# A change to a kernel

A Trainium2 kernel in raw Bass. Each change is traced through the code before it is run; then its result is given, and at the end why.

## The inputs

The reference program's inputs, by name, type and shape:

~~~text
L0_attn_x: float32 [8, 512, 128]
L0_attn_W_attn: float32 [128, 384]
L0_attn_W_proj: float32 [128, 128]
L0_ffn_router_w: float32 [128, 8]
L0_ffn_w1: float32 [8, 128, 512]
L0_ffn_w2: float32 [8, 512, 128]
L0_c: float32 [8, 128]
L0_wmod: float32 [128, 768]
L1_attn_w_in: float32 [128, 384]
L1_attn_w_gate: float32 [128, 256]
L1_attn_b_gate: float32 [256]
L1_attn_amplitudes: float32 [16, 21]
L1_attn_sharpness: float32 [16, 21]
L1_attn_offsets: float32 [16, 21]
L1_ffn_g1: float32 [128]
L1_ffn_Wq: float32 [128, 128]
L1_ffn_Wdkv: float32 [128, 64]
L1_ffn_Wuk: float32 [64, 128]
L1_ffn_Wuv: float32 [64, 128]
L1_ffn_Wo: float32 [128, 128]
L1_ffn_g2: float32 [128]
L1_ffn_gate_w: float32 [128, 8]
L1_ffn_w1: float32 [8, 128, 256]
L1_ffn_w2: float32 [8, 256, 128]
L1_c: float32 [8, 128]
L1_wmod: float32 [128, 768]
~~~

## The kernel

This version passes the check below. Parts that the changes do not touch are left out, as marked.

~~~python
import concourse.bass as bass
from concourse import mybir
from contextlib import ExitStack
from dataclasses import dataclass
FP32 = mybir.dt.float32
BF16 = mybir.dt.bfloat16
INT32 = mybir.dt.int32
ALU = mybir.AluOpType
ACT = mybir.ActivationFunctionType
AX = mybir.AxisListType
P = 128
B = 8
T = 512
TT = T // P
C = 128
# ... lines 16 to 22 left out
E = 8
CAP = B * T // E
F0 = 512
F1 = 256
# ... lines 27 to 35 left out
class Chain:
    def __init__(self, eng, sem, base=0, links=0, turn=None):
        self.eng, self.sem, self.base, self.links, self.turn, self.n = eng, sem, base, links, turn, 0
    def link(self, ins, passed=None):
# ... lines 40 to 43 left out
        elif passed is None:
            self.eng.wait_ge(self.sem, self.turn * self.links + (self.base + self.n))
        else:
            wait_apart(self.eng, self.sem, self.turn * self.links + (self.base + self.n), passed)
# ... lines 48 to 54 left out
def adaln_kernel(nc, L0_attn_x, L0_attn_W_attn, L0_attn_W_proj, L0_ffn_router_w, L0_ffn_w1, L0_ffn_w2,
# ... lines 56 to 59 left out
    bias_dram = nc.dram_tensor("bias_dram", (H, 2 * T), FP32, kind="Internal").ap()
    slots_in = nc.dram_tensor("slots_in", (E * CAP, C), FP32, kind="Internal").ap()
    slots_out = nc.dram_tensor("slots_out", (E * CAP, C), FP32, kind="Internal").ap()
# ... lines 63 to 67 left out
    placed_dram = [nc.dram_tensor(f"placed_dram{g}", (2 * P * PAIRS_OF[g], C), FP32, kind="Internal").ap() for g in range(len(GROUPS))]
    table_dram = nc.dram_tensor("table_dram", (E, P, 2 * F1), FP32, kind="Internal").ap()
    ctx = ExitStack()
    with ctx:
        def sb(name, shape, dt=FP32, where=ctx):
            return where.enter_context(nc.sbuf_tensor(name, shape, dt))
        def sem(name):
            return ctx.enter_context(nc.semaphore(name))
# ... lines 76 to 119 left out
    for name, k, at in PRODUCTS:
# ... lines 121 to 125 left out
def product_slots():
    slots, freed, count = {}, {}, {True: 0, False: 0}
# ... lines 128 to 137 left out
def layer0_phase(nc, sb_, sem, ps, x_sb, ident, half, mod_col, mods_dram, bias_dram, gate_keep, slot_all, slots_in,
                 parts_dram, marks_dram, x, W_attn, W_proj, router_w, c0, wmod0, c1, wmod1, amplitudes, sharpness, offsets):
    local = ExitStack()
    with local:
        def sb(name, shape, dt=FP32):
            return sb_(name, shape, dt, local)
# ... lines 144 to 181 left out
        X = sb("X", [P, PAIRS, NL])
# ... lines 183 to 196 left out
        first = sb("first", [P, TT, E])
        top = sb("top", [P, TT])
        onehot = sb("onehot", [P, TT, E])
        before = sb("before", [P, TT + 1, E])
        count = sb("count", [P, TT, E])
        pos1 = sb("pos1", [P, TT])
        keep = sb("keep", [P, TT])
        slot = sb("slot", [P, TT])
# ... lines 205 to 305 left out
        def spread(sp, dst, dram, s, w, sem_):
            for n in range(3):
                src = [[H * w, HD], [0, 3] if s == 0 else [C * w, 3], [1, H * w]]
                at = (3 * s + (n if s == 0 else 0)) * C * w
                sp.dma_start(dst[3 * HD * n:3 * HD * (n + 1), s].rearrange("r h t -> r (h t)"),
                             bass.AP(dram.tensor, at, src)).then_inc(sem_, 16)
# ... lines 312 to 314 left out
        with nc.Block() as block:
            @block.sync
            def _(sp):
                def load_x(b):
# ... lines 319 to 375 left out
            def _(pool):
# ... lines 377 to 461 left out
            def _(act):
# ... lines 463 to 467 left out
                def evacuate(name, b, k):
# ... lines 469 to 473 left out
                    if name == "bT":
                        nc.scalar.copy(bias_hr[:, k * T:(k + 1) * T], src[0:H]).then_inc(freed_act, 1)
# ... lines 476 to 523 left out
                for m in steps:
                    for what in products(m - 1):
                        evacuate(*what)
                    for b in range(B):
# ... lines 528 to 535 left out
                        if off in (8, 12):
# ... lines 537 to 540 left out
                            nc.scalar.copy(NvT[:, i % 2], ps[:, NV_BANK, i % 2 * P:(i % 2 + 1) * P]).then_inc(nv_moved, 1)
# ... lines 542 to 564 left out
            def _(pe):
# ... lines 566 to 738 left out
            def _(dve):
# ... lines 740 to 907 left out
                def tail(b, off):
# ... lines 909 to 956 left out
                    if off == 2 * PHASES + 4:
# ... lines 958 to 971 left out
                        nc.vector.tensor_copy(slot_all[:, b * TT:(b + 1) * TT], slot[:]).then_inc(slot_ready, 1)
                for m in steps:
                    b, p = divmod(m, PHASES)
                    if 0 <= b < B:
                        n, r = divmod(p, 3)
                        for f in range(2):
# ... lines 978 to 987 left out
                            dst, by, shift, ready = ((X, -1.0, eye7, x_ready), (X, -1.0, eye15, x_ready),
# ... lines 989 to 1019 left out
def expert_programs(nc, sb_, sem, ps, ident, strips, bias_dram, slots_in, slots_out, experts_stored, strips_loaded, w1, w2):
    local = ExitStack()
    with local:
        def sb(name, shape, dt=FP32):
            return sb_(name, shape, dt, local)
# ... lines 1025 to 1052 left out
    def gpsimd(pool):
        pool.wait_ge(expert_loaded[5], 48)
        for h in range(STRIP_HEADS):
            src = bass.AP(bias_dram.tensor, h * 2 * T, [[1, P], [1, STRIP]])
# ... lines 1057 to 1066 left out
    def tensor(pe):
        def turn(e):
# ... lines 1069 to 1074 left out
        def hidden(e):
# ... lines 1076 to 1090 left out
        turn(0)
        for e in range(E):
            hidden(e)
            if e + 1 < E:
                turn(e + 1)
# ... lines 1096 to 1113 left out
TILES = H * TT
FT1 = F1 // P
# ... lines 1116 to 1118 left out
BIAS = B * TILES
ALL = BIAS + LATE
ORDERED = [(a, m - a * LATE) for m in range(ALL) for a in range(2) if 0 <= m - a * LATE < BIAS]
NUMBER = {what: n for n, what in enumerate(ORDERED)}
PRE_OF = {b - 1: b for b in range(1, B)}
MID_OF = {b + 1: b for b in range(B)}
PARTS = [(0, 0), (0, 1)] + [p for b in range(2, B) for p in ((0, b), (1, b - 2))] + [(1, B - 2), (1, B - 1)]
PART_NO = {p: n for n, p in enumerate(PARTS)}
# ... lines 1127 to 1133 stand in the diff
HALVES = 2
def more(a, b):
    return 4 if a == 1 and b >= CAUSAL_B else 0
# ... lines 1137 to 1139 left out
    return begin(a, c) + (T_LAG, B_LAG)[a] + more(a, c // TILES)
def values_step(a, u):
    return begin(a, 4 * u) + (V_AT, W_AT)[a] + more(a, u // 16)
# ... lines 1143 to 1149 stand in the diff
MIXED_STAGES = dict(wo=1, add=3, square=5, var=8, power=9, scale=15, turn=17, logits=19, top0=21, top1=25, both=25, gap=27, count=28,
                    place=37, gates=37, scatter=38, plan=(50, 52, 54, 56, 58), fold=41)
LATE_STAGES = dict(wo=2, add=5, square=7, var=9, power=10, scale=11, turn=14, logits=17, top0=20, top1=22, both=24, gap=25, count=27,
                   place=30, gates=30, scatter=31, plan=(32, 33, 34, 35, 36), fold=38)
SCATTER_EVERY = {0: 2, 1: 2, 2: 2, 3: 2, 4: 4, 5: 1}
DENSE_STAGES = dict(wo=1, add=3, square=4, power=5, scale=7, turn=10, logits=12, top0=15, top1=16, gap=18,
                    combine=20, first=18, each=6, second=2, tanh=1, mul=2, ye=9, half=2, sum=2)
LAST_STAGES = dict(wo=0, add=1, square=2, power=3, scale=4, turn=5, logits=7, top0=9, top1=9, gap=10,
                   combine=11, first=8, each=2, second=0, tanh=1, mul=1, ye=3, half=0, sum=2)
GROUP_OF = {b: g for g, batches in enumerate(GROUPS) for b in batches}
REGION = [T * len(batches) for batches in GROUPS]
REGION_BASE = [E * sum(REGION[:g]) for g in range(len(GROUPS))]
# ... lines 1162 to 1176 stand in the diff
def routing(b):
    return MIXED_STAGES if b < ROUTED - 2 else LATE_STAGES
def router_steps(b):
# ... lines 1180 to 1182 left out
def hidden_at(b, e, f):
    p = dense(b)
    return p["first"] + p["each"] * e + p["second"] * f
def ye_at(b, e, u):
    p = dense(b)
    return p["first"] + p["each"] * e + p["ye"] + p["half"] * u
def sum_at(b, e, u):
    return ye_at(b, e, u) + dense(b)["sum"]
def dense_done(b):
    return sum_at(b, E - 1, HALVES - 1) + 1
STEPS = MOE_START[B - 1] + dense_done(B - 1) + 1
XY_BUFS, QUADS, E_BUFS, VW = 4, 2, 3, HD + 2
# ... lines 1195 to 1198 left out
LOADED_BEFORE = 48
# ... lines 1200 to 1205 left out
def tiles_at(m):
    return [(a, m - a * LATE) for a in range(2) if 0 <= m - a * LATE < BIAS]
def tiles_until(m):
    return min(m + 1, BIAS) + max(0, min(m + 1 - LATE, BIAS))
def router_at(m):
    return [(b, m - MOE_START[b]) for b in range(ROUTED) if 0 <= m - MOE_START[b] <= router_steps(b)]
def scatter_at(m):
    found = []
    for b in range(ROUTED):
        part, off = divmod(m - MOE_START[b] - routing(b)["scatter"], SCATTER_EVERY[b])
        if off == 0 and 0 <= part < 2 * TT:
            found.append((b, part))
    return found
def gather_at(m):
    found = []
    for b, (first, every) in COMBINE.items():
        part, off = divmod(m - first, every)
        if off == 0 and 0 <= part < 2 * TT:
            found.append((b, part))
# ... lines 1225 to 1227 left out
def pairs_at(m, stage):
    return [n for n, (_, at) in enumerate(BLOCK_PAIRS) if at + PAIR_STAGES[stage] == m]
def combine_at(m, stage):
    return [b for b in COMBINE if combine_step(b, stage) == m]
def plans_before(m):
    return sum(MOE_START[batches[-1]] + routing(batches[-1])["plan"][-1] < m for batches in GROUPS)
# ... lines 1234 to 1237 left out
def stack_loads():
# ... lines 1239 to 1241 left out
    for m, a, k in sorted(steps):
        n = stack_buffer(a, k)
        past = used.setdefault(n, [])
        found[a, k] = m, n, len(past) + 1, past[-1] if past else None
        past.append((a, k))
        if a == 1:
            maxima[k] = sum(x == 1 for x, _ in past)
    return found, maxima
STACK_LOADS, MAXIMA = stack_loads()
MADE_AT = [(-1, ("xp", 0))] + [(TILES * s + 11, ("xp", b)) for s, b in PRE_OF.items()] + [
    (TILES * s + 43, ("xm", b)) for s, b in MID_OF.items()] + [(MOE_START[b] + routing(b)["scale"], ("xf", b)) for b in range(ROUTED)] + [
    (MOE_START[b] + dense(b)["scale"], ("xf", b)) for b in DENSE]
TOKENS_MADE = {what: n for n, (_, what) in enumerate(sorted(MADE_AT))}
VARIANCE_AT = [(-1, (0, 0))] + [(TILES * s + 9, (0, b)) for s, b in PRE_OF.items()] + [
# ... lines 1256 to 1264 left out
def turns():
    at = {m: [] for m in range(-1, STEPS)}
# ... lines 1267 to 1287 left out
    for n, (_, first) in enumerate(BLOCK_PAIRS):
# ... lines 1289 to 1291 left out
TURNS_AT = turns()
# ... lines 1293 to 1297 left out
def turn_places():
    banks, used = {}, {}
    holds = {3: (-9, None), 4: (-9, None), SIDE2: (-9, None)}
    for m in range(-1, STEPS):
        hidden = pairs_at(m, "hidden") if m >= 0 else []
        free = (3, 4) if hidden or m >= MOE_START[DENSE[0]] + DENSE_STAGES["first"] - 1 else (3, 4, SIDE2)
        todo = sorted(TURNS_AT[m], key=lambda what: what[0] != "T")
        for what in [w for w in todo if w[0] == "T"] + hidden + [w for w in todo if w[0] != "T"]:
            if what in hidden:
                used["hidden", what] = holds[SIDE2][1]
                holds[SIDE2] = m + 3, ("hidden", what)
# ... lines 1309 to 1314 left out
def values_at(m):
    return [(a, u) for a in range(2) for u in range(max(0, (m - a * LATE) // 4 - 10), min(BIAS // 4, (m - a * LATE) // 4 + 1))
            if values_step(a, u) == m]
VALUES = [what for m in range(STEPS) for what in values_at(m)]
UNIT = {what: n for n, what in enumerate(VALUES)}
OUTS = sorted([(a, k) for a in range(2) for k in range(4 * B)], key=lambda what: out_step(*what))
OUT = {what: n for n, what in enumerate(OUTS)}
def outs_at(m, later=0):
    return [what for what in OUTS if out_step(*what) + later == m]
# ... lines 1324 to 1332 left out
def layer1_phase(nc, sb_, sem, ps, x_sb, ident, half, mod_col, mods_dram, bias_dram, parts_dram, gate_keep,
                 slot_all, slots_in, slots_out, rows_dram, placed_dram, table_dram, ex_w1, ex_w2, w_in, w_gate, b_gate, g1, Wq, Wdkv, Wuk, Wuv, Wo, g2, gate_w, w1, w2, out):
    local = ExitStack()
    with local:
        def sb(name, shape, dt=FP32):
            return sb_(name, shape, dt, local)
# ... lines 1339 to 1370 left out
        experts = expert_programs(nc, sb_, sem, ps, ident, strips, bias_dram, slots_in, slots_out, experts_stored,
# ... lines 1372 to 1379 left out
        XY = sb("l1_XY", [P, XY_BUFS, T])
# ... lines 1381 to 1383 left out
        max_rows = sb("max_rows", [3 * GROUP, 2, P], BF16)
        PT = sb("PT", [P, QUADS, 4, TT, P])
        spare = PT[:].rearrange("p a j k q -> p (a j k q)")
# ... lines 1387 to 1398 stand in the diff
        parts = sb("l1_parts", [P, 2, 3, T], BF16)
        gated = sb("l1_gated", [P, TT, 2 * C])
        latT = gated[0:LAT].rearrange("p t c -> p (t c)")[:, 0:T]
# ... lines 1402 to 1456 left out
        moved = sem("moved")
# ... lines 1458 to 1465 left out
        rows_cleared = sem("rows_cleared")
        x_folded = sem("x_folded")
        both_ready = sem("both_ready")
# ... lines 1469 to 1481 stand in the diff
        table_stored = l1_loaded
        hid_ready = sem("hid_ready")
        hid_tanh = sem("hid_tanh")
# ... lines 1485 to 1493 left out
        def hidden_bank(b, e, f):
            return SIDE + f if b < B - 1 else (2 + FT1 * e + f) % 3
# ... lines 1496 to 1503 left out
        def wait_turned(eng, what):
            eng.wait_ge(turned, SLOT[what] + 1)
        def wait_moved(eng, what):
            eng.wait_ge(moved, SLOT[what] + 1)
        with nc.Block() as block:
            @block.sync
            def _(sp):
                sync_loads, sync_stores = experts.sync
# ... lines 1512 to 1529 left out
                def moe_row(b):
                    if b == B - 1:
                        sp.wait_ge(x_done, X_DONE.index(b - 1) + 1)
                    elif b:
# ... lines 1534 to 1539 left out
                def store_parts(a, b):
                    n = PART_NO[a, b]
                    for k in range(2):
                        sp.wait_ge(parts_ready, 2 * n + k + 1)
                        if b >= 2 and k == 0:
                            for g in range(G):
                                _, buffer, count, _ = STACK_LOADS[a, 4 * (b - 2) + g]
                                sp.wait_ge(stacked[buffer], 96 * count)
                        sp.dma_start(parts_dram[a, b % 2, k].rearrange("n p t -> p n t"), parts[:, k]).then_inc(parts_stored, 16)
                    sp.wait_ge(parts_stored, 32 * n + 32)
                def stack_up(a, k):
                    b = k // 4
                    _, buffer, count, before = STACK_LOADS[a, k]
                    if before is not None and before[0] == 0:
                        sp.wait_ge(scores_ready, NUMBER[0, before[1] * GROUP + GROUP - 1] + 1)
                    elif before is not None:
                        wait_turned(sp, ("T", (1, before[1] * GROUP + GROUP - 1)))
                    for r in range(2):
                        for n in range(3):
                            rows = [[H * T, HD], [0, 3] if r == 0 else [C * T, 3], [1, 4 * T]]
                            at = (2 * a + b % 2) * 6 * C * T + (3 * r + (n if r == 0 else 0)) * C * T + head_group(a, k) * 4 * T
                            sp.dma_start(stack[3 * HD * n:3 * HD * (n + 1), r, 4 * buffer:4 * (buffer + 1), :].rearrange("r h t -> r (h t)"),
                                         bass.AP(parts_dram.tensor, at, rows)).then_inc(stacked[buffer], 16)
                def next_strips(b, g):
# ... lines 1564 to 1568 left out
                    src = bass.AP(bias_dram.tensor, hg * 4 * 2 * T, [[1, P], [2 * T, 4], [1, STRIP]])
# ... lines 1570 to 1579 left out
                def store_table():
                    sp.dma_start(table_dram[:, :, 0:F1], w1).then_inc(table_stored, 16)
                    for f in range(FT1):
                        sp.dma_start(table_dram[:, :, F1 + f * C:F1 + (f + 1) * C], w2[:, f * P:(f + 1) * P, :]).then_inc(table_stored, 16)
                def stack_max(k):
                    n = stack_buffer(1, k)
                    wait_moved(sp, ("mx", k))
                    sp.dma_start(stack[STACK:STACK + 3, 0, 4 * n:4 * (n + 1), :].rearrange("n h (q c) -> n (h q) c", c=P),
                                  max_rows[:, k % 2, :]).then_inc(max_stacked[n], 16)
# ... lines 1589 to 1595 stand in the diff
                def load_block_rows(n):
                    g, i = BLOCK_PAIRS[n][0], PAIR_IN_GROUP[n]
                    if i == 0:
                        sp.wait_ge(planned, g + 1)
                        sp.wait_ge(rows_scattered, 16 * 2 * TT * (GROUPS[g][-1] + 1))
                    if n >= X_BUFS:
                        wait_turned(sp, ("bx", n - X_BUFS))
# ... lines 1603 to 1624 stand in the diff
                def clear_rows(r):
                    if r >= REGION[0] // (4 * P):
                        sp.wait_ge(rows_cleared, 16 * r)
# ... lines 1628 to 1630 left out
                for m in range(STEPS):
# ... lines 1632 to 1637 left out
                    for name, k in TURNS_AT[m - 1]:
                        if name == "mx":
                            stack_max(k)
                        if name == "by":
# ... lines 1642 to 1651 stand in the diff
                        store_parts(1, mid)
                    for (a, k), load in STACK_LOADS.items():
                        if load[0] == m:
# ... lines 1655 to 1657 left out
                    if pre is not None and pre < B - 1 and i == 60:
                        pre_row(pre + 1)
                    if mid is not None and mid < B - 1 and i == 61:
# ... lines 1661 to 1675 left out
            def _(pool):
# ... lines 1677 to 1700 left out
                experts.gpsimd(pool)
                def gather(b, tiles):
# ... lines 1703 to 1706 left out
                    for t in tiles:
                        nc.gpsimd.indirect_dma_start(y0[:, t, :], None, slots_out,
                                                     bass.IndirectOffsetOnAxis(ap=slot_all[:, b * TT + t:b * TT + t + 1], axis=0),
# ... lines 1710 to 1713 left out
                def shift(c):
                    pool.wait_ge(shifted, NUMBER[0, c] + 1)
                    nc.gpsimd.tensor_scalar(XY[:, c % XY_BUFS], XY[:, c % XY_BUFS], -1.0, nmax[:, c % 8:c % 8 + 1],
# ... lines 1717 to 1727 left out
                def scatter(b, part):
                    g = GROUP_OF[b]
                    if part == 0:
                        pool.wait_ge(rows_chosen, b + 1)
                        if b == GROUPS[g][0]:
                            pool.wait_ge(rows_cleared, 16 * (sum(REGION[:g + 1]) // (4 * P)))
                    k, t = divmod(part, TT)
                    nc.gpsimd.indirect_dma_start(rows_dram.rearrange("n p c -> (n p) c"),
                                                 bass.IndirectOffsetOnAxis(ap=row_index[:, k, t:t + 1], axis=0),
                                                 xf[:, t, :], None, bounds_check=REGION_ROWS - 1,
                                                 oob_is_err=False).then_inc(rows_scattered, 16)
                def gather_placed(b, part):
# ... lines 1740 to 1746 stand in the diff
                    nc.gpsimd.indirect_dma_start(y_tok[:, k, t, :], None, placed_dram[g],
                                                 bass.IndirectOffsetOnAxis(ap=placed_index[:, b, k, t:t + 1], axis=0),
                                                 bounds_check=2 * P * PAIRS_OF[g] - 1, oob_is_err=False).then_inc(y_gathered, 16)
# ... lines 1750 to 1761 left out
                for m in range(STEPS):
                    s, i = divmod(m, TILES)
                    if 0 <= m - 1 < BIAS:
# ... lines 1765 to 1769 left out
                    if pre is not None and i == 10:
                        power(0, pre)
                    if pre is not None and pre < B - 1 and i - GATHER_AT in range(0, 4 * TT, 4):
                        gather(pre + 1, [(i - GATHER_AT) // 4])
                    if mid is not None and i == 32:
                        power(1, mid)
                    if mid is not None and i == 42:
                        power(2, mid)
                    for half_ in range(2):
                        if mid is not None and i == 19 + half_:
                            gate_sum(mid, half_)
                    for k in range(2):
                        if pre is not None and i == 25 + 4 * k:
                            last_part(k, 0, pre)
                        if mid is not None and i == 52 + 4 * k:
# ... lines 1785 to 1796 left out
            def _(act):
                experts.scalar(act)
# ... lines 1799 to 1803 left out
                def move(a, c):
                    _, q, j = tile_of(c)
# ... lines 1806 to 1809 left out
                    if a == 0:
                        nc.scalar.activation(PT[:, u % QUADS, j], src.rearrange("p (k q) -> p k q", q=P),
                                             ACT.Exp).then_inc(moved, 1)
                    else:
                        nc.scalar.activation(turned_keys(q)[:, j], src[:, 0:T - q * P], ACT.Exp).then_inc(moved, 1)
                def o_out(a, k):
# ... lines 1816 to 1818 left out
                    nc.scalar.copy(O_sb[:], ps[:, o_bank(a, k), :]).then_inc(o_evac, 1)
                def evacuate(name, k):
# ... lines 1821 to 1824 left out
                    if name == "mx":
                        if k >= 2:
                            act.wait_ge(max_stacked[stack_buffer(1, k - 2)], 16 * MAXIMA[k - 2])
                        nc.scalar.copy(max_rows[:, k % 2, :], src[0:3 * GROUP, 0:P]).then_inc(moved, 1)
                    if name == "O":
                        if OUT[k]:
                            act.wait_ge(otok_ready, OUT[k])
                        nc.scalar.copy(o_raw[:], src).then_inc(moved, 1)
                    if name == "turn":
# ... lines 1834 to 1836 left out
                        nc.scalar.copy(oT[:], src).then_inc(moved, 1)
                    if name in ("gate0", "gate1"):
                        half_ = gated[:, 0:2, :] if name == "gate0" else gated[:, 2:4, :]
                        nc.scalar.copy(half_, src.rearrange("p (t c) -> p t c", t=2)).then_inc(moved, 1)
                    if name == "xm":
                        nc.scalar.activation(hT[:], src, ACT.Copy, scale=g1_col[:]).then_inc(moved, 1)
                    if name == "xp":
                        nc.scalar.activation(hT[:], src, ACT.Identity, bias=mod_col[:, 1, 0, k:k + 1],
                                             scale=mod_col[:, 1, 1, k:k + 1]).then_inc(moved, 1)
                    if name == "xf":
                        nc.scalar.activation(fT[:], src, ACT.Copy, scale=g2_col[:]).then_inc(moved, 1)
                    if name in ("pq", "mq"):
                        past = PART_NO[(0 if name == "pq" else 1), k]
                        if past:
                            act.wait_ge(parts_ready, 2 * past)
                            act.wait_ge(parts_stored, 32 * past)
                        nc.scalar.activation(qk[:, 0, :], src, ACT.Copy, scale=float(HD) ** -0.5)
                        nc.scalar.activation(parts[:, 0, 0, :], src, ACT.Copy, scale=float(HD) ** -0.5).then_inc(moved, 1)
                    if name in ("pk", "mk"):
                        nc.scalar.copy(qk[:, 1, :], src)
                        nc.scalar.copy(parts[:, 1, 0, :], src).then_inc(moved, 1)
                    if name == "ml":
                        at = TILES * (k + 1) + 48
                        if plans_before(at):
                            act.wait_ge(planned, plans_before(at))
                        nc.scalar.copy(latT, src[0:LAT]).then_inc(moved, 1)
                    if name in ("pv", "mv"):
                        a = 0 if name == "pv" else 1
                        nc.scalar.copy(v_aug[a][k % 2][:, :, :, 0:HD], src.rearrange("p (t h d) -> p t h d", t=TT, h=H)).then_inc(moved, 1)
                    if name == "wo":
                        if k:
                            act.wait_ge(rows_scattered, 16 * 2 * TT * min(k, ROUTED))
                        nc.scalar.copy(xf[:], src.rearrange("p (t c) -> p t c", t=TT)).then_inc(moved, 1)
                    if name == "lg":
                        if k:
                            act.wait_ge(gap_ready, k)
                        nc.scalar.copy(logit[:], src[:, 0:TT * E].rearrange("p (t e) -> p t e", t=TT)).then_inc(moved, 1)
                    if name == "ct":
                        if k:
                            act.wait_ge(rows_chosen, k)
                        if k == GROUPS[GROUP_OF[k]][0] and GROUP_OF[k]:
                            act.wait_ge(planned, GROUP_OF[k])
                        n = TT + 1 if k == GROUPS[GROUP_OF[k]][-1] else TT
                        nc.scalar.copy(counts[:, 0:n], src[:, 0:n * E].rearrange("p (t e) -> p t e", t=n)).then_inc(moved, 1)
                    if name == "bx":
# ... lines 1882 to 1890 stand in the diff
                    act.dma_start(w2_e[:, n % E_BUFS], w2[e].rearrange("(f p) c -> p f c", p=P)).then_inc(experts_loaded[n % E_BUFS], 16)
                def first_experts():
                    act.wait_ge(o_ready, UNIT[0, BIAS // 4 - 1] + 1)
# ... lines 1894 to 1903 left out
                def block_exponent(n):
                    act.wait_ge(block_hid_ready, n + 1)
                    if n:
                        wait_turned(act, ("by", n - 1))
                    nc.scalar.activation(hid_b[:].rearrange("p i f s -> p (i f s)"), ps[:, SIDE2, :], ACT.Tanh,
                                         scale=0.5).then_inc(block_tanh, 1)
                def moe(b, i):
# ... lines 1911 to 1918 left out
                    for e in range(E):
                        n = DENSE.index(b) * E + e
                        for f in range(FT1):
                            if i == hidden_at(b, e, f) + p["tanh"]:
                                act.wait_ge(hid_ready, n * FT1 + f + 1)
# ... lines 1924 to 1927 left out
                for m in range(STEPS):
# ... lines 1929 to 1947 left out
                    for n in pairs_at(m, "tanh"):
                        block_exponent(n)
                    if m == BIAS + 20:
# ... lines 1951 to 1954 left out
            def _(pe):
                experts.tensor(pe)
                pe.wait_ge(l1_loaded, 16 * 11)
                pe.wait_ge(l1_pool, 18 + len(GROUPS))
                def scores(n):
                    a, c = ORDERED[n]
                    k, q, j = tile_of(c)
                    _, buffer, count, _ = STACK_LOADS[a, k]
                    h = 4 * buffer + j
                    if c % GROUP == 0:
                        pe.wait_ge(stacked[buffer], 96 * count)
# ... lines 1966 to 1970 left out
                def wait_freed(last):
                    if last is not None and last[0] == "hidden":
                        pe.wait_ge(block_hid_evac, last[1] + 1)
                    elif last is not None:
                        pe.wait_ge(moved, SLOT[last] + 1)
# ... lines 1976 to 2023 left out
                def turn(name, k):
# ... lines 2025 to 2036 left out
                    if name == "turn":
# ... lines 2038 to 2041 left out
                    if name in ("gate0", "gate1"):
                        if name == "gate0":
                            wait_moved(pe, ("turn", (0, k)))
# ... lines 2045 to 2066 left out
                    if name == "wo":
                        wait_moved(pe, ("turn", (1, k)))
# ... lines 2069 to 2075 left out
                        last = tokens_before(k, to)
                    if name == "bx":
                        pe.wait_ge(x_loaded[k % X_BUFS], 32 * (k // X_BUFS + 1))
                        for i in range(2):
# ... lines 2080 to 2090 stand in the diff
                    mine = GROUPS[GROUP_OF[b]].index(b)
                    to = ps[:, bank_, 0:TT * E].rearrange("p (t e) -> p t e", t=TT)
                    nc.tensor.matmul(to, upto[:], both[:, mine], start=True, stop=False)
                    for i in range(mine):
# ... lines 2095 to 2097 left out
                        last = nc.tensor.matmul(to[:, t + 1:TT], ones[:], bc(both[:, mine, t:t + 1, :], [P, TT - 1 - t, E]),
                                                start=False, stop=(t == TT - 2))
                    if b == GROUPS[GROUP_OF[b]][-1]:
                        last = nc.tensor.matmul(ps[:, bank_, TT * E:(TT + 1) * E], ones[:], counted[:], start=True, stop=True)
# ... lines 2102 to 2113 stand in the diff
                        n = DENSE.index(b) * E + e
                        for f in range(FT1):
                            if i == hidden_at(b, e, f):
                                if f == 0:
                                    pe.wait_ge(experts_loaded[n % E_BUFS], LOADED_BEFORE + (n // E_BUFS + 1) * 32)
                                if b == B - 1:
                                    if e == 0 and f == 0:
                                        wait_moved(pe, ("xf", b))
                                        pe.wait_ge(shifted, 2 * BIAS)
                                    elif e >= 1:
                                        pe.wait_ge(hid_evac, n * FT1 + f - 2)
                                elif e == 0 and f == 0:
                                    wait_moved(pe, ("xf", b))
                                    pe.wait_ge(o_evac, OUT[1, 4 * CAUSAL_B - 1] + 1)
                                elif e == 0:
                                    wait_freed(LAST_SIDE2)
                                elif e == 1:
                                    pe.wait_ge(hid_evac, (n - 1) * FT1 + f + 1)
# ... lines 2132 to 2135 left out
                        for u in range(HALVES):
                            if i == ye_at(b, e, u):
                                if u == 0:
                                    pe.wait_ge(hid_evac, (n + 1) * FT1)
                                if b < B - 1 and e < E - 1:
                                    pe.wait_ge(hid_evac, (n + 1) * FT1 + u + 1)
                                elif n:
                                    pe.wait_ge(ye_added, (n - 1) * HALVES + u + 1)
                                for t in (2 * u, 2 * u + 1):
                                    for f in range(FT1):
                                        last = nc.tensor.matmul(ps[:, SIDE + u, t * C:(t + 1) * C], hid[:, e % 2, f, t * P:(t + 1) * P],
                                                                w2_e[:, n % E_BUFS, f, :], start=(f == 0), stop=(f == FT1 - 1))
                                last.then_inc(ye_ready, 1)
                for what in TURNS_AT[-1]:
                    turn(*what)
                scores(0)
                scores(1)
                for m in range(STEPS):
                    ahead = list(range(tiles_until(m - 1) + 2, min(tiles_until(m) + 2, 2 * BIAS)))
                    first = [what for what in TURNS_AT[m] if what[0] == "T"]
                    for n in range(max(len(ahead), len(first))):
                        if n < len(first):
                            turn(*first[n])
                        if n < len(ahead):
                            scores(ahead[n])
                    for n in pairs_at(m, "hidden"):
                        block_hidden(n)
                    for what in TURNS_AT[m]:
                        if what[0] != "T":
                            turn(*what)
# ... lines 2166 to 2170 left out
            def _(dve):
                experts.vector(dve)
# ... lines 2173 to 2195 left out
                def shift(a, c):
# ... lines 2197 to 2207 left out
                    else:
                        if c % GROUP == 0 and k >= 2:
                            dve.wait_ge(max_split, k - 1)
                        first = T - P - q * P
# ... lines 2212 to 2216 left out
                def divide(a, k):
# ... lines 2218 to 2220 left out
                    if g == 0 and b:
                        wait_turned(dve, ("turn", (a, b - 1)))
# ... lines 2223 to 2286 left out
                def mid(b, i):
                    h = h_of(b)
                    if i == 23:
                        dve.wait_ge(sigmoid_ready, b + 1)
                        if 3 <= b:
                            dve.wait_ge(x_folded, min(b - 2, ROUTED))
# ... lines 2293 to 2376 left out
                def place(b):
# ... lines 2378 to 2389 left out
                def gate_pair(b):
                    dve.wait_ge(gap_exp, 2 * b + 2 if b < ROUTED else ROUTED + b + 1)
# ... lines 2392 to 2396 left out
                def plan_blocks(g, step):
                    count = 2 * PAIRS_OF[g]
# ... lines 2399 to 2433 left out
                    if step == 3:
                        linked()
                        link(nc.vector.tensor_reduce(block_at[:, 0:count], wide_b[:, 0:count], AX.X, ALU.add))
                        if g >= 2:
                            wait_turned(dve, ("by", sum(PAIRS_OF[:g - 1]) - 1))
# ... lines 2439 to 2444 left out
                    if step == 4:
# ... lines 2446 to 2454 left out
                        nc.vector.tensor_copy(placed_index[:, GROUPS[g][0]:GROUPS[g][0] + batches], placed[:, 0:batches]).then_inc(planned, 1)
# ... lines 2456 to 2501 left out
                def moe(b, i):
# ... lines 2503 to 2522 left out
                    for e in range(E):
                        n_ = DENSE.index(b) * E + e
                        for f in range(FT1):
                            if i == hidden_at(b, e, f) + p["mul"]:
                                dve.wait_ge(hid_tanh, n_ * FT1 + f + 1)
# ... lines 2528 to 2584 left out
def kernel(**inputs):
# ... lines 2586 to 2591 left out
    for name in _INS:
# ... lines 2593 to 2595 left out
        for first in _BY_WIDTH.get(name, ()):
# ... lines 2597 to 2599 left out
        args.append(nc.dram_tensor(f"in_{name}_dram", a.shape, _mybir.dt.from_np(a.dtype), kind="ExternalInput").ap())
    for i, (shape, dtype) in enumerate(_OUTS):
        dt = _mybir.dt.from_np(_np.dtype(dtype))
        args.append(nc.dram_tensor(f"out_{i}_dram", shape, dt, kind="ExternalOutput").ap())
# ... lines 2604 to 2606 left out
~~~

## The check

Each version is built for the chip and then run in the instruction-level simulator with its race detector on. The run must end, and the outputs must be finite and agree with the reference within bounds. A version can fail by a data race, a semaphore race, a deadlock, NaN or inf, wrong values, a read of memory that it has not written, or a refusal by the build. The simulator fills memory that was never written with NaN and refuses most reads of bytes that still belong to an earlier tile. The race detector takes semaphore waits and drains, with what follows from them, as order. Queue order serves between TensorE's matmuls and transposes, except in the row-tile case below; on another engine it does not order a compute instruction's write after an earlier compute instruction's read, whatever the distance. It also counts as data races, when nothing orders them, two engines on one PSUM bank and 32-partition quadrant, reads included; two matmuls from different row tiles of one tiling mode into one bank and quadrant; and two Pool instructions in which different Q7 cores both read or both write the same 16 partitions, the cores being counted from each operand's start partition. A wait on an engine's compute instruction covers its earlier compute instructions. Most reads of SBUF or PSUM bytes last written under another tensor's name are refused, padding included.

## Change 1, to the kernel above

~~~diff
--- before.py
+++ after.py
@@ -1127,7 +1127,7 @@
 HEAD_GROUPS = ((0, 1, 2, 3), (3, 2, 1, 0))
 T_LAG, B_LAG, MX_AT = 3, 22, 2
 V_AT, W_AT = 8, 28
-OUT_AT = (22, 42)
+OUT_AT = (24, 42)
 GROUPS = ((0, 1), (2, 3), (4, 5))
 DENSE = (B - 2, B - 1)
 ROUTED = B - len(DENSE)
@@ -1143,7 +1143,7 @@
 def out_step(a, k):
     return begin(a, GROUP * k) + OUT_AT[a] + more(a, k // 4)
 def divide_step(a, k):
-    return out_step(a, k) + (4 if a == 1 and k // 4 > ROUTED - 2 else 7)
+    return out_step(a, k) + (5 if a == 0 else 4 if k // 4 > ROUTED - 2 else 7)
 def turn_step(a, b):
     return divide_step(a, 4 * b + 3) + (1 if a == 1 and b > ROUTED - 2 else 2)
 MOE_START = {b: turn_step(1, b) + 1 for b in range(B)}
@@ -1162,15 +1162,27 @@
 REGION_ROWS = E * sum(REGION)
 PAIRS_OF = [(2 * T * len(batches) // P + E) // 2 for batches in GROUPS]
 MOST = 2 * max(PAIRS_OF)
-PAIR_STAGES = dict(load_x=-6, load_up=-2, load_down=2, turn=0, hidden=3, tanh=4, mul=5, out=6)
-X_BUFS, W_BUFS = 2, 2
+PAIR_STAGES = dict(load_x=-6, turn=0, hidden=3, tanh=4, mul=5, out=6)
+X_BUFS, W_BUFS, Y_BUFS = 2, 2, 2
 PAIR_WINDOWS = ((0, MOE_START[1] + 68, 12, 8), (1, MOE_START[3] + 68, 12, 4), (2, MOE_START[5] + 46, 12, 3))
 BLOCK_PAIRS = [(g, first + pitch * i) for g, first, count, pitch in PAIR_WINDOWS for i in range(count)]
 PAIR_IN_GROUP = [sum(h == g for h, _ in BLOCK_PAIRS[:n]) for n, (g, _) in enumerate(BLOCK_PAIRS)]
+WIDE_FROM = sum(PAIRS_OF[:-1])
+def weight_places():
+    places, last = {}, {}
+    for n, (_, at) in enumerate(BLOCK_PAIRS):
+        slot = n % W_BUFS if n < WIDE_FROM else (n - WIDE_FROM + W_BUFS) % (2 * W_BUFS)
+        past = last.setdefault(slot, [])
+        before = past[-1] if past else None
+        earliest = BLOCK_PAIRS[before][1] + PAIR_STAGES["out"] + 1 if before is not None else 0
+        places[n] = max(at - 7, earliest), slot, len(past) + 1, before
+        past.append(n)
+    return places
+WEIGHTS = weight_places()
 CLEAR_AT = (56, 130, 184, 248, 312)
 TABLE_AT = TILES + 56
-COMBINE = {0: (486, 3), 1: (516, 3), 2: (552, 2), 3: (570, 2), 4: (642, 1), 5: (656, 1)}
-COMBINE_ADD, COMBINE_DONE = 5, 6
+COMBINE = {0: (486, 3), 1: (520, 3), 2: (552, 2), 3: (602, 3), 4: (642, 1), 5: (660, 1)}
+COMBINE_ADD, COMBINE_DONE = 9, 10
 def combine_step(b, stage):
     first, every = COMBINE[b]
     return first + {"row": 0, "add": (2 * TT - 1) * every + COMBINE_ADD, "done": (2 * TT - 1) * every + COMBINE_DONE}[stage]
@@ -1387,12 +1399,13 @@
         hid = spare[:, 0:2 * FT1 * T].rearrange("p (a f t) -> p a f t", a=2, f=FT1)
         w1_e = spare[:, 2048:2048 + E_BUFS * F1].rearrange("p (a f) -> p a f", a=E_BUFS)
         w2_e = spare[:, 3072:3072 + E_BUFS * F1].rearrange("p (a f c) -> p a f c", a=E_BUFS, f=FT1)
-        up_b = sb("up_b", [P, W_BUFS, 2, F1])
-        down_b = sb("down_b", [P, W_BUFS, 2, F1])
+        w_own = sb("w_own", [P, W_BUFS, 2, 2 * F1])
+        w_late = XY[:].rearrange("p a t -> p (a t)").rearrange("p (n i f) -> p n i f", n=W_BUFS, i=2)
+        w_b = [w_own[:, n] for n in range(W_BUFS)] + [w_late[:, n] for n in range(W_BUFS)]
         x_b = sb("x_b", [P, X_BUFS, 2, C])
         xT_b = sb("xT_b", [P, 2, P])
         hid_b = sb("hid_b", [P, 2, FT1, P])
-        y_b = sb("y_b", [P, 2, C])
+        y_b = sb("y_b", [P, Y_BUFS, 2, C])
         PT_even = sb("PT_even", [P, 4, T])
         PT_odd = sb("PT_odd", [P, 4, T - P])
         qk = sb("l1_qk", [P, 2, T])
@@ -1469,13 +1482,12 @@
         rows_chosen = sem("rows_chosen")
         rows_scattered = sem("rows_scattered")
         planned = sem("planned")
-        up_loaded = experts.loaded[0:2]
-        down_loaded = experts.loaded[2:4]
+        w_loaded = experts.loaded[0:4]
         x_loaded = [sem(f"rows_in{n}") for n in range(X_BUFS)]
         block_hid_ready = sem("block_hid_ready")
         block_tanh = sem("block_tanh")
         block_hid_evac = sem("block_hid_evac")
-        block_y_stored = sem("block_y_stored")
+        block_y_stored = [sem(f"block_y_stored{n}") for n in range(Y_BUFS)]
         combine_row = sem("combine_row")
         y_gathered = sem("y_gathered")
         experts_loaded = experts.loaded[4:7]
@@ -1589,7 +1601,7 @@
                 def store_block(n):
                     wait_moved(sp, ("by", n))
                     g, first = BLOCK_PAIRS[n][0], 2 * P * PAIR_IN_GROUP[n]
-                    sp.dma_start(placed_dram[g][first:first + 2 * P, :].rearrange("(k p) c -> p k c", p=P), y_b[:]).then_inc(block_y_stored, 16)
+                    sp.dma_start(placed_dram[g][first:first + 2 * P, :].rearrange("(k p) c -> p k c", p=P), y_b[:, n % Y_BUFS]).then_inc(block_y_stored[n % Y_BUFS], 16)
                 def planned_at(g, row, j, most):
                     return nc.values_load(plan[0:1, g % 2, row, j:j + 1], engines=(mybir.EngineType.SP,), min_val=0, max_val=most,
                                           skip_runtime_bounds_check_because="the plan holds it within these bounds")
@@ -1603,22 +1615,20 @@
                     for k in range(2):
                         at = planned_at(g, 0, 2 * i + k, REGION_ROWS // P - 1)
                         sp.dma_start(x_b[:, n % X_BUFS, k, :], rows_dram[bass.ds(at, 1)].rearrange("a p c -> p (a c)")).then_inc(x_loaded[n % X_BUFS], 16)
-                def load_block_up(n):
+                def load_block_weights(n):
                     g, i = BLOCK_PAIRS[n][0], PAIR_IN_GROUP[n]
+                    _, slot, count, before = WEIGHTS[n]
+                    if i == 0:
+                        sp.wait_ge(planned, g + 1)
                     if n == 0:
                         sp.wait_ge(table_stored, 16 * (11 + 1 + FT1))
-                    if n >= W_BUFS:
-                        sp.wait_ge(block_hid_ready, n - W_BUFS + 1)
+                    if before is not None:
+                        wait_turned(sp, ("by", before))
+                    elif slot >= W_BUFS:
+                        wait_turned(sp, ("T", (0, BIAS - 1)))
                     for k in range(2):
                         e = planned_at(g, 1, 2 * i + k, E - 1)
-                        sp.dma_start(up_b[:, n % W_BUFS, k, :], table_dram[bass.ds(e, 1), :, 0:F1].rearrange("a p f -> p (a f)")).then_inc(up_loaded[n % W_BUFS], 16)
-                def load_block_down(n):
-                    g, i = BLOCK_PAIRS[n][0], PAIR_IN_GROUP[n]
-                    if n >= W_BUFS:
-                        wait_turned(sp, ("by", n - W_BUFS))
-                    for k in range(2):
-                        e = planned_at(g, 1, 2 * i + k, E - 1)
-                        sp.dma_start(down_b[:, n % W_BUFS, k, :], table_dram[bass.ds(e, 1), :, F1:2 * F1].rearrange("a p f -> p (a f)")).then_inc(down_loaded[n % W_BUFS], 16)
+                        sp.dma_start(w_b[slot][:, k, :], table_dram[bass.ds(e, 1)].rearrange("a p f -> p (a f)")).then_inc(w_loaded[slot], 16)
                 def store_x(b):
                     sp.wait_ge(x_done, X_DONE.index(b) + 1)
                     sp.dma_start(out[b].rearrange("(t p) c -> p t c", p=P), x_rows(b)).then_inc(stored, 16)
@@ -1642,10 +1652,9 @@
                             store_block(k)
                     for n in pairs_at(m, "load_x"):
                         load_block_rows(n)
-                    for n in pairs_at(m, "load_up"):
-                        load_block_up(n)
-                    for n in pairs_at(m, "load_down"):
-                        load_block_down(n)
+                    for n, place in WEIGHTS.items():
+                        if place[0] == m:
+                            load_block_weights(n)
                     if pre is not None and i == 30:
                         store_parts(0, pre)
                     if mid is not None and i == 57:
@@ -1740,7 +1749,8 @@
                     g, n = GROUP_OF[b], COMBINED.index(b)
                     if part == 0:
                         pool.wait_ge(planned, g + 1)
-                        pool.wait_ge(block_y_stored, 16 * sum(PAIRS_OF[:g + 1]))
+                        for h in range(Y_BUFS):
+                            pool.wait_ge(block_y_stored[h], 16 * ((sum(PAIRS_OF[:g + 1]) + Y_BUFS - 1 - h) // Y_BUFS))
                         if n:
                             pool.wait_ge(x_done, X_DONE.index(COMBINED[n - 1]) + 1)
                     k, t = divmod(part, TT)
@@ -1882,9 +1892,9 @@
                         nc.scalar.activation(xT_b[:], src[:, 0:2 * P].rearrange("p (i s) -> p i s", i=2), ACT.Copy,
                                              scale=g2_col[:]).then_inc(moved, 1)
                     if name == "by":
-                        if k:
-                            act.wait_ge(block_y_stored, 16 * k)
-                        nc.scalar.copy(y_b[:], src[:, 0:2 * C].rearrange("p (i c) -> p i c", i=2)).then_inc(moved, 1)
+                        if k >= Y_BUFS:
+                            act.wait_ge(block_y_stored[k % Y_BUFS], 16 * (k // Y_BUFS))
+                        nc.scalar.copy(y_b[:, k % Y_BUFS], src[:, 0:2 * C].rearrange("p (i c) -> p i c", i=2)).then_inc(moved, 1)
                 def expert(n):
                     e = n % E
                     act.dma_start(w1_e[:, n % E_BUFS], w1[e]).then_inc(experts_loaded[n % E_BUFS], 16)
@@ -2080,11 +2090,10 @@
                             last = nc.tensor.transpose(ps[:, to, i * P:(i + 1) * P], x_b[:, k % X_BUFS, i, :], ident[:])
                     if name == "by":
                         pe.wait_ge(block_hid_evac, k + 1)
-                        pe.wait_ge(down_loaded[k % W_BUFS], LOADED_BEFORE + 32 * (k // W_BUFS + 1))
                         for i in range(2):
                             for f in range(FT1):
                                 last = nc.tensor.matmul(ps[:, to, i * C:(i + 1) * C], hid_b[:, i, f, :],
-                                                        down_b[:, k % W_BUFS, i, f * C:(f + 1) * C], start=(f == 0), stop=(f == FT1 - 1))
+                                                        w_b[WEIGHTS[k][1]][:, i, F1 + f * C:F1 + (f + 1) * C], start=(f == 0), stop=(f == FT1 - 1))
                     last.then_inc(turned, 1)
                 def tokens_before(b, bank_):
                     pe.wait_ge(both_ready, b + 1)
@@ -2102,12 +2111,12 @@
                     return last
                 def block_hidden(n):
                     wait_moved(pe, ("bx", n))
-                    pe.wait_ge(up_loaded[n % W_BUFS], LOADED_BEFORE + 32 * (n // W_BUFS + 1))
+                    pe.wait_ge(w_loaded[WEIGHTS[n][1]], LOADED_BEFORE + 32 * WEIGHTS[n][2])
                     wait_freed(USED_BY["hidden", n])
                     for i in range(2):
                         for f in range(FT1):
                             last = nc.tensor.matmul(ps[:, SIDE2, (2 * i + f) * P:(2 * i + f + 1) * P],
-                                                    up_b[:, n % W_BUFS, i, f * P:(f + 1) * P], xT_b[:, i, :], start=True, stop=True)
+                                                    w_b[WEIGHTS[n][1]][:, i, f * P:(f + 1) * P], xT_b[:, i, :], start=True, stop=True)
                     last.then_inc(block_hid_ready, 1)
                 def moe(b, i):
                     for e in range(E):
~~~

### Trace

1. Hunks in diff order.
   - `OUT_AT` a=0 goes 22→24.
   - `divide_step` offset for a=0 goes 7→5; a=1 keeps 4 or 7.
   - `PAIR_STAGES` loses `load_up` and `load_down`. `Y_BUFS`=2, `WIDE_FROM` and `weight_places` are new. `COMBINE` steps move and add/done become 9/10.
   - `up_b` and `down_b` become `w_own` plus `w_late`, a view of `XY`; `y_b` gets two slots.
   - `w_loaded` = `experts.loaded[0:4]`; `block_y_stored` becomes a list of two.
   - SP: `store_block` picks a slot; one `load_block_weights` replaces two loads, issued from `WEIGHTS`.
   - Pool: `gather_placed` waits on two store semaphores. ACT: "by" waits per slot.
   - PE: "by" loses its `down_loaded` wait; `block_hidden` waits `w_loaded`.

2. Shapes. `XY` is [P, 4, 512], 2048 fp32 per partition. `w_late` as `(n i f)` with n=2, i=2 gives f=512, exactly 2048. `w_own` holds 2·2·512 = 2048 fp32, and the old pair held 1024+1024. `y_b` grows by 1 KiB per partition. The total cannot be formed from printed lines, and the growth is small. All the new buffers are fp32 SBUF. One semaphore is added against a hardware 256; the full count is not printed.

3. Layout of a weight row. `store_table` puts w1 in columns 0:F1 and w2 half f at F1+f·C. The DMA `table_dram[bass.ds(e, 1)]` brings 512 columns into `w_b[slot][:, k, :]`. Hidden reads `f * P:(f + 1) * P` within 0:256, and "by" reads `F1 + f * C`, 256:512. The halves match.

4. Slots and counts. PAIRS_OF = (16+8)/2 = 12 each, so WIDE_FROM = 24 and there are 36 pairs. n=0→slot 0 count 1; n=1→slot 1 count 1; n=2→slot 0 count 2, before 0. n=23→slot 1 count 12. n=24→(0+2)%4=2, count 1, before None; n=25→3; n=26→0, count 13, before 22; n=28→2, before 24; n=35→(11+2)%4=1, count 15, before 31. PE waits 48+32·count, and each load adds 32.
   Can a later load meet an earlier wait? The next load on that slot first does `wait_turned(sp, ("by", before))`. PE issues "by" after `block_hidden(before)` has passed its wait. No semaphore race there.

5. Removed waits. "by" on `down_loaded`: both halves now arrive in the same DMA, and `block_hidden(n)` waited for the full 32 earlier in PE's in-order stream. The `block_hid_ready` wait guarded up_b's reuse; "by" of the same pair is later on PE than its hidden, and a wait on an engine's compute instruction covers its earlier compute instructions, so `w_own` is free on both halves.

6. Load timing. Window 0 (pitch 8): before is n-2 at at-16, out at-10, so the load is at at-7. Window 1 (pitch 4): before at at-8, its out at-2, load at at-1; hidden is at+3. Window 2 (pitch 3): before n-4 at at-12, out at-6, load at at-5. In each case the awaited "by" lies in an earlier step than the SP step waiting for it, so this adds no cycle. The load sits after `store_block` in the step, so the store is not trapped behind it.

7. Weights now load at at-7, one step before `load_block_rows`. Is the plan read early? `if i == 0: sp.wait_ge(planned, g + 1)` covers n=0, 12, 24, and SP order covers the rest. Last plan stages are MOE_START+58 for g=0,1 against a load at +61, and +36 against +39 for g=2. The group-2 plan overwrites buffer 0 after `wait_turned(dve, ("by", 11))`, and SP's reads for pair 11 precede that "by". `table_stored` is waited at n=0 with 224. Ordered.

8. `w_late` over `XY`: do attention tiles still use these bytes? Pool's `shift(c)` waits `NUMBER[0, c]` and rewrites `XY[:, c % XY_BUFS]`, so this use is for a=0. Pairs 24 and 25 wait `("T", (0, BIAS - 1))`, the last transpose of a=0. PE's T needs Pool's shift, which needs DVE's, though the printed part shows only the latter link. Later loads on slots 2 and 3 wait for "by" of 24 and up. Whether DVE's a=1 branch or some tail buffer touches `XY` lies in omitted lines; the a=1 exponent is shown to read PSUM `src` into `turned_keys`. The name stays `XY`, so the view causes no refusal by tensor name.

9. `y_b`. ACT for k=2 waits `block_y_stored[0]` ≥ 16, for k=3 `[1]` ≥ 16, for k=35 `[1]` ≥ 272 = 16·17. Pair 33 is the 17th odd store. Stores on one semaphore are serialised, since store k+2 follows ACT's copy, which waited for store k. Two in-flight stores never share a semaphore, the hazard the Trainium skill's DMA page describes. Pool: sum 12 → 6 and 6; 24 → 12 and 12; 36 → 18 and 18. Complete.

10. a=0 outputs. Divide is 24+5 = 29, formerly 22+7 = 29, so divide, turn and MOE_START do not move. The last value unit of a group is at begin+12+8 = 20, before 24. The next group's first unit is at 16+8 = 24, the same step as the output copy. Could PE and ACT block each other? ACT's copy needs units from step 20 only. A PE wait on `o_evac` would then be met, provided ACT has nothing before it needing later PE work; those schedule lines are omitted. The "O" chain has 5 steps before divide, and a=1 already runs with 4. If `begin` is the tile number plus LATE, the a=1 output comes 2 steps sooner after a=0's than before. `O_sb` is single, so this is tighter; its wait is not printed.

11. `COMBINE`: b=0: 486+21+10 = 517 < 520; b=1: 520+21+10 = 551 < 552; b=2: 552+14+10 = 576 < 602; b=3: 602+31 = 633 < 642; b=4: 642+17 = 659 < 660; b=5 ends 677. The `x_done` wait of each gather names the previous combine, done earlier. With LATE estimated near 128, MOE_START[1], [3] and [5] are about 292, 420 and 544 to 548, so group stores end near 455, 539 and 634, before 486, 552 and 642. The `y_gathered` waits keep the adds ordered whatever the distance.

12. Weighing. No printed line gives a certain fault. The riskiest new access is the DMA into `w_late`, closed by `wait_turned(sp, ("T", (0, BIAS - 1)))` as far as a=0 goes. What remains is an unseen `XY` user (a race) and the shorter output spacing around `O_sb` (a deadlock). The forecast is a pass.

Verdict before the run: it passes the check (chance of passing: 70 in 100).

### Result

The version passed the check. It also gave the right result on a Trainium2 chip.

## Why change 1 passed

A near version deadlocked:

~~~text
DeadlockException: Deadlock detected!
simulate(): machine quiescent with 24 timeline(s) still parked — deadlock:
  core 0 I-11097: parked on SemWait { wait: SyncWait { sync_type: semaphore, id: 221, ant_name: Some("moved"), wait_mode: sem_ge_imm, wait_value: Some(1019), wait_reg: None }, receive_overhead_ns: 0 }
  core 0 I-13648: parked on SemWait { wait: SyncWait { sync_type: semaphore, id: 250, ant_name: Some("x_done"), wait_mode: sem_ge_imm, wait_value: Some(1), wait_reg: None }, receive_overhead_ns: 8 }
[cut]
~~~

From that version to this one:

~~~diff
--- before.py
+++ after.py
@@ -1750,6 +1750,6 @@
                     if part == 0:
                         pool.wait_ge(planned, g + 1)
-                        for n in range(Y_BUFS):
-                            pool.wait_ge(block_y_stored[n], 16 * ((sum(PAIRS_OF[:g + 1]) + Y_BUFS - 1 - n) // Y_BUFS))
+                        for h in range(Y_BUFS):
+                            pool.wait_ge(block_y_stored[h], 16 * ((sum(PAIRS_OF[:g + 1]) + Y_BUFS - 1 - h) // Y_BUFS))
                         if n:
                             pool.wait_ge(x_done, X_DONE.index(COMBINED[n - 1]) + 1)
~~~

The place that could most easily have broken is the new store wait in `gather_placed`. `n` there is the combine's position, from `g, n = GROUP_OF[b], COMBINED.index(b)`, and after the store waits `if n:` uses it to decide whether to wait for the previous combine. The passing version loops with `for h in range(Y_BUFS):`, so `n` keeps its value. At n = 0 there is no `x_done` wait.

The near version looped with `for n in range(Y_BUFS)`. Python leaves n = 1 after the loop, so every batch's first gather waited for `X_DONE.index(COMBINED[0]) + 1`. For the batch `COMBINED[0]` that is its own completion, which needs the gather standing behind the wait. The message fits: I-13648 is parked on `x_done` with `wait_value: Some(1)`. I-11097, parked on `moved` at 1019, is likely a consequence; the cut message does not name the pair.

The rule comes from the code and from Python's scoping. The counts are sound in both versions: 6 and 6, 12 and 12, 18 and 18.

The trace in hindsight. The forecast was right. Step 9 checked the new Pool waits by count (6, 12 and 18 per slot, all correct) but never followed the loop variable into `if n:`. Step 11 says "The x_done wait of each gather names the previous combine": false for the first, which at n = 0 has no such wait.

Step 6, "In each case" with "load at at-1" and "load at at-5", covers only pairs whose predecessor is in the same window: n = 12 and 13, and 24 to 27, load at at-7 (24 and 25 have no predecessor; the gap for the others is estimated with LATE near 128).

Step 7 opens with "Weights now load at at-7, one step before `load_block_rows`". That is false for most pairs of the later windows and contradicts step 6: pairs 14 to 23 load at at-1 and pairs 28 to 35 at at-5, both after the rows at at-6. Its argument about the plan still holds, because the first pair of each group does load at at-7 and waits for `planned`.

Steps 8 and 10, and the step estimates in 11, rested on left-out lines or a guessed LATE. The pass settles the `XY` and `O_sb` doubts for the checker; the chip run only gave the right result.

To carry over. When a change wraps an existing wait in a new Python loop, check whether its loop variable reuses a name that later lines of the same function read, and work out the first trip's waits with the value it is left with.
